# A change to a kernel

A Trainium2 kernel in raw Bass. Each change is traced through the code before it is run; then its result is given, and at the end why.

## The inputs

From the reference program:

~~~python
kernel_name = 'mk_macaron_d2_jaxref_r8_988ce7'
~~~

The reference program's inputs, by name, type and shape:

~~~text
L0_attn_x: float32 [4, 512, 128]
L0_attn_Wq: float32 [128, 128]
L0_attn_bq: float32 [128]
L0_attn_Wk: float32 [128, 128]
L0_attn_bk: float32 [128]
L0_attn_Wv: float32 [128, 128]
L0_attn_bv: float32 [128]
L0_attn_Wo: float32 [128, 128]
L0_attn_bo: float32 [128]
L0_attn_phase: float32 [16, 3]
L0_attn_threshold: float32 []
L0_attn_temperature: float32 []
L0_ffn_wqkv: float32 [2, 128, 1536]
L0_ffn_q_scale: float32 [2, 64]
L0_ffn_k_scale: float32 [2, 64]
L0_ffn_wo: float32 [2, 512, 128]
L0_ffn_ln_g: float32 [2, 128]
L0_ffn_ln_b: float32 [2, 128]
L0_ffn_w1: float32 [2, 128, 682]
L0_ffn_b1: float32 [2, 682]
L0_ffn_w2: float32 [2, 341, 128]
L0_ffn_b2: float32 [2, 128]
L1_attn_qkv_w: float32 [128, 384]
L1_attn_qkv_b: float32 [384]
L1_attn_qn_scale: float32 [8]
L1_attn_qn_bias: float32 [8]
L1_attn_kn_scale: float32 [8]
L1_attn_kn_bias: float32 [8]
L1_attn_ttt_gate: float32 [128, 512]
L1_attn_ttt_val: float32 [128, 512]
L1_attn_ttt_proj: float32 [512, 128]
L1_attn_proj_w: float32 [128, 128]
L1_attn_proj_b: float32 [128]
L1_ffn_ln_gamma: float32 [128]
L1_ffn_ln_beta: float32 [128]
L1_ffn_router_w: float32 [128, 8]
L1_ffn_gate_up_w: float32 [8, 128, 1024]
L1_ffn_down_w: float32 [8, 512, 128]
L1_ffn_shared_gate_up_w: float32 [128, 256]
L1_ffn_shared_down_w: float32 [128, 128]
~~~

## The kernel

This version passes the check below. Parts that the changes do not touch are left out, as marked.

~~~python
import numpy as np
import concourse.bass as bass
from concourse import mybir
from contextlib import ExitStack
F32 = mybir.dt.float32
BF16 = mybir.dt.bfloat16
F32R = mybir.dt.float32r
U32 = mybir.dt.uint32
I32 = mybir.dt.int32
ALU = mybir.AluOpType
ACT = mybir.ActivationFunctionType
AX = mybir.AxisListType
B, L, D = 4, 512, 128
P = 128
TPB = L // P
LN_EPS = 1e-5
DEPTH, HEADS, DH, WINDOW = 2, 8, 64, 64
INNER = HEADS * DH
# ... lines 19 to 23 left out
NCH = INNER // P
UNITS = 2 * TPB
# ... lines 26 to 38 left out
LS = 36
LN2 = float(np.log(2.0))
NBLOCKS = B * L * 2 // P + E - 1
XW = D + 1
C_ID, C_ONES, C_BEFORE, C_BLK32, C_BLK8, C_MASK = 0, 128, 256, 384, 512, 640
C_RAMP = 896
C_FULL = C_RAMP + E
C_TRI = C_FULL + 16
C_BLK = C_TRI + E * E
C_TOK = C_BLK + NBLOCKS
C_N = C_TOK + 2 * B * TPB
def shape_constants():
    c = np.zeros((P, C_N), np.float32)
    r = np.arange(P)
    c[:, C_ID:C_ID + P] = np.eye(P)
# ... lines 54 to 60 stand in the diff
    c[:, C_MASK + P:C_MASK + 2 * P] = np.where(ok, 0.0, -1e30)
    c[:, C_BEFORE:C_BEFORE + P] = r[:, None] < r[None]
    c[:, C_RAMP:C_RAMP + E] = E - np.arange(E)
    c[:, C_FULL:C_FULL + 16] = P * np.arange(16)
    e = np.arange(E)
    c[:, C_TRI:C_TRI + E * E] = (e[None] < e[:, None]).reshape(-1)
    c[:, C_BLK:C_BLK + NBLOCKS] = np.arange(NBLOCKS)
    c[:, C_TOK:C_TOK + 2 * B * TPB] = np.arange(2 * B * TPB)[None] * P + r[:, None]
    return c
def empty_slots():
    c = np.zeros((NBLOCKS * P, XW), np.float32)
    c[:, D] = 2 * B * L + np.arange(NBLOCKS * P)
    return c
def rotary_tables():
    half = np.arange(0, DH, 2, dtype=np.float32)
    inv = (np.float32(1.0) / np.float32(10000.0) ** (half / np.float32(DH))).astype(np.float32)
    t = np.arange(L, dtype=np.float32)
    fr = (t[:, None] * inv[None]).astype(np.float32).astype(np.float64)
    base = (half + np.float32(0.4 * DH)) / np.float32(1.4 * DH)
    power = (t - L // 2) / np.float32(WINDOW // 2)
# ... lines 81 to 83 left out
    return np.stack([np.tile(a, (GROUP, 1)) for a in tabs], 1).astype(np.float32)
# ... lines 85 to 88 left out
START = 1
CARRY = 512
def at(n, per, k=0):
    return n * per + k
def reuse(n, per, k, depth):
    return at(n, per, k - depth + 1 if k >= depth else 0)
def build(nc, I, out, stop=None):
    ctx = ExitStack()
    with ctx:
# ... lines 98 to 108 left out
        def s(name):
            name = carried[name][0] if name in carried else name
            if name not in sems:
                sems[name] = ctx.enter_context(nc.semaphore(name))
            return sems[name]
        def sb(name, shape, dt=F32):
            return ctx.enter_context(nc.sbuf_tensor(name, shape, dt))
        PS = ctx.enter_context(nc.psum_tensor("PS", [P, 8, 512], F32))
# ... lines 117 to 172 left out
        wqkv = carve([DEPTH, 3 * INNER])
# ... lines 174 to 181 left out
        wqkv_lo = carve([DEPTH, 3 * INNER], F32R)
# ... lines 183 to 190 left out
        def plain_wait(eng):
            eng.sem_inc(s("passed"), 1)
# ... lines 193 to 229 left out
        def product(pe, bank, weights, hi, lo, first=True, last=True):
            w_hi, w_lo = weights
            pe.matmul(bank, w_hi, hi, start=first, stop=False)
            pe.matmul(bank, w_hi, lo, start=False, stop=False)
            return pe.matmul(bank, w_lo, hi, start=False, stop=last)
        stage_memory(arena_r)
        h_hi, h_lo = carve([WINDOW + L], F32R), carve([WINDOW + L], F32R)
        wqkv_hi = carve([DEPTH, 3 * INNER], F32R)
# ... lines 238 to 252 left out
        ks = carve([NCH, WINDOW + L])
        vs = carve([2, TPB, INNER])
# ... lines 255 to 261 left out
        PAIRS = 4
        ROWS = B * DEPTH
        def of_row(f, r):
            return B * DEPTH * f + r, r // B, r % B
        def e_input(f, b):
            return first_ln[f"ffn{f}"] + max(2 * b - 1, 0)
        def e_hidden(f, r):
            return first_ln[f"ffn{f}"] + (2 * r + 2 if r < B - 1 else r + B)
        def ffn_weights():
            return [(wqkv[:, layer], wqkv_hi[:, layer], wqkv_lo[:, layer]) for layer in range(DEPTH)]
        FFN_SPLITS = DEPTH
        def pair_bank(r, j):
            return 0 if r == 0 and j % 2 else 5
        def pair_free(r, J, j):
            return J - 1 if r == 0 and j else J
        def ffn_pe(pe, f):
            def project(r, j):
                N, layer, b = of_row(f, r)
                J = at(N, PAIRS, j)
# ... lines 281 to 288 stand in the diff
                h = (h_hi[:, WINDOW:], h_lo[:, WINDOW:])
                first = (j % 2) * INNER + (j // 2) * 2 * P
                for half in range(2):
                    c = slice(first + half * P, first + half * P + P)
                    product(pe, PS[:, o + half, :], tuple(a[:, layer, c] for a in (wqkv_hi, wqkv_lo)), *h).then_inc(s("proj"), 1)
            def sums(r, j):
                J = at(of_row(f, r)[0], PAIRS, j)
                pe.wait_ge(s("sq_summed"), START + J + 1)
                pe.wait_ge(s("qk_log"), START + pair_free(r, J, j))
                pe.matmul(PS[:, pair_bank(r, j) + 2, :], blk32, t_sum[:, j % 2, :], start=True, stop=True).then_inc(s("qk_sums"), 1)
            def project_values(r, *pieces):
                N, layer, b = of_row(f, r)
                for i in pieces:
# ... lines 302 to 311 stand in the diff
                if c % 2 == 0:
                    pe.wait_ge(s("qk_scaled"), START + at(N, 2 * PAIRS, PAIRS if r and c == 0 else 2 * PAIRS))
                pe.wait_ge(s("p_exp"), START + at(N, TPB * UNITS, TPB * 2 * c))
                for par in range(2):
                    pe.matmul(PS[:, par, :], ident_b[:], mask_b[:].rearrange("p a b -> p (a b)"), start=True, stop=False,
                              skip_group_check=True)
                for t in range(TPB):
                    for half in range(2):
                        i = c // 2 * 2 + half
                        for w in range(2):
                            a = t * P + w * WINDOW
# ... lines 323 to 330 stand in the diff
                N = of_row(f, r)[0]
                pe.wait_ge(s("p_normed"), START + at(N, UNITS, u + 1))
                pe.wait_ge(s("pT_ready"), START + at(N, UNITS, u))
                for t in range(TPB):
                    tr = pe.transpose(PS[:, 2, t * P:(t + 1) * P], pn[:, u % 2, t, :], ident)
                tr.then_inc(s("pT_done"), 1)
# ... lines 337 to 344 stand in the diff
                    for w in range(2):
                        for par in range(2):
                            u = 2 * c + par
                            mm = pe.matmul(PS[DH * par:DH * par + DH, 4, t * P + w * WINDOW:t * P + (w + 1) * WINDOW],
                                           vs[:, 1 - w, t, u * DH:(u + 1) * DH], pT[:, par, t, w * WINDOW:(w + 1) * WINDOW],
                                           start=True, stop=True)
                            if (t, w) == (TPB - 1, 1):
                                mm.then_inc(s("pv_done"), 1)
            def attended(r):
                N, layer, b = of_row(f, r)
                pe.wait_ge(s("oT_ready"), START + at(N, NCH, NCH))
                pe.wait_ge(s("y_added"), START + N)
                for c in range(NCH):
                    mm = pe.matmul(PS[:, 3, :], wo[:, layer, c, :], oT[:, c, :], start=c == 0, stop=c == NCH - 1)
                mm.then_inc(s("wo_ready"), 1)
            def hidden_mean(r):
                pe.wait_ge(s("h2_ready"), START + at(of_row(f, r)[0], 2, 2))
                ln_mean(h2[:], 3)
            def hidden_variance(r):
                ln_variance(e_hidden(f, r), 3)
            def hidden_gates(r):
# ... lines 366 to 373 stand in the diff
                              stop=True).then_inc(s("ffn_proj"), 1)
            def hidden_linear(r):
                N, layer, b = of_row(f, r)
                for c, (o, n) in enumerate(HCH):
                    pe.wait_ge(s("gelu_ready"), START + at(N, 3, c + 1))
                    pe.matmul(PS[0:n, 5 + c, :], w1[:, layer, o:o + n], ln2[:], start=True, stop=True).then_inc(s("ffn_proj"), 1)
            def hidden_out(r, last_ln):
                N, layer, b = of_row(f, r)
                pe.wait_ge(s("ln_rstd_step"), START + at(last_ln, 2, 1))
                for c, (o, n) in enumerate(HCH):
                    pe.wait_ge(s("hid_ready"), START + at(N, 3, c + 1))
                    mm = pe.matmul(PS[:, 3, :], w2[0:n, layer, c, :], hid[0:n, c, :], start=c == 0, stop=c == 2)
                mm.then_inc(s("ffn_out"), 1)
            def row(r):
# ... lines 388 to 406 stand in the diff
                    ln_mean(xT[:, b_in, :], 3)
                if p is not None:
                    hidden_gates(p)
                values(r, 0)
                if b_in is not None:
                    ln_variance(e_input(f, b_in), 3)
                turned(r, 2)
                scores(r, 2)
                turned(r, 3)
                if p is not None:
                    hidden_linear(p)
                values(r, 1)
                if p is not None:
                    hidden_out(p, e_hidden(f, p) if b_in is None else e_input(f, b_in))
                def proj(j):
                    if nx is not None:
                        project(nx, j)
                def total(j):
                    if nx is not None:
                        sums(nx, j)
                proj(0)
                turned(r, 4)
                scores(r, 3)
                turned(r, 5)
                total(0)
                proj(1)
                values(r, 2)
                turned(r, 6)
                total(1)
                proj(2)
                turned(r, 7)
# ... lines 438 to 443 stand in the diff
            pe.wait_ge(s("low_by_dve"), START + FFN_SPLITS * f + 1)
            for j in range(PAIRS + 1):
                if j < PAIRS:
                    project(0, j)
# ... lines 448 to 453 stand in the diff
            hidden_mean(r)
            hidden_variance(r)
            hidden_gates(r)
            hidden_linear(r)
            hidden_out(r, e_hidden(f, r))
        def ffn_act(act, f):
            def entered(r):
                N, layer, b = of_row(f, r)
                if layer == 0:
# ... lines 463 to 469 stand in the diff
                act.wait_ge(s("sq_summed"), START + reuse(N, PAIRS, j, 2))
                for half in (1, 0):
                    if half:
                        act.wait_ge(s("proj"), START + at(N, 2 * PAIRS, 2 * j + 2))
                    else:
                        act.wait_ge(s("rot_products"), START + at(N, 4 * PAIRS, 4 * j + 2))
                    act.activation(t_sq[:, j % 2, half, :], PS[:, pair_bank(r, j) + half, :], ACT.Square).then_inc(s("qk_squared"), 1)
            def rnorm(r, j):
                N = of_row(f, r)[0]
                J = at(N, PAIRS, j)
                act.wait_ge(s("qk_sums"), START + J + 1)
                act.wait_ge(s("qk_rnorm"), START + reuse(N, PAIRS, j, 2))
                act.wait_ge(s("qk_scaled"), START + 2 * reuse(N, PAIRS, j, 2))
                act.activation(t_rn[:, j % 2, :], PS[:, pair_bank(r, j) + 2, :], ACT.Ln, bias=c_tiny, scale=2.0 ** LS).then_inc(s("qk_log"), 1)
                act.wait_ge(s("qk_log"), START + J + 1)
                act.activation(t_rn[:, j % 2, :], t_rn[:, j % 2, :], ACT.Exp, bias=c_norm, scale=-0.5).then_inc(s("qk_rnorm"), 1)
            def take_values(r, i):
# ... lines 487 to 494 stand in the diff
                act.wait_ge(s("p_normed"), START + reuse(N, UNITS, u, 2))
                for t in range(TPB):
                    act.activation(pr[:, u % 2, t, :], PS[:, u % 2, t * P:(t + 1) * P], ACT.Exp, bias=nmax[:, u % 2, t:t + 1],
                                   accum_out=psum_[:, u % 2, t:t + 1]).then_inc(s("p_exp"), 1)
            def take_heads(r, c):
                N = of_row(f, r)[0]
                act.wait_ge(s("pv_done"), START + at(N, UNITS, 2 * c + 2))
                if c == 0:
                    act.wait_ge(s("wo_ready"), START + at(N, 1))
                act.activation(oT[:, c, :], PS[:, 4, :], ACT.Copy).then_inc(s("oT_ready"), 1)
            def hidden_input(r):
                N, layer, b = of_row(f, r)
                act.wait_ge(s("wo_added"), START + at(N, 1, 1))
                act.activation(h2[64:128, 1:L], y[64:128, b, 0:L - 1], ACT.Copy).then_inc(s("h2_ready"), 1)
            def gelu(r):
                N, layer, b = of_row(f, r)
                act.wait_ge(s("qk_scaled"), START + at(min(N + 2, B * DEPTH * (f + 1)), 2 * PAIRS))
                for c, (o, n) in enumerate(HCH):
                    act.wait_ge(s("ffn_proj"), START + at(N, 6, c + 1))
                    act.activation(gl[0:n, c, :], PS[0:n, 5 + c, :], ACT.Gelu,
                                   bias=fcol[0:n, layer, 10 + c:11 + c]).then_inc(s("gelu_ready"), 1)
                act.preload_act_table_set("natural_log_exp_and_others")
            def row(r):
                p = r - 1 if r else None
                nx = r + 1 if r + 1 < ROWS else None
                b_in = nx if nx is not None and nx < B else None
                if p is not None:
                    hidden_input(p)
                take_values(r, 0)
                exponentials(r, 0)
                take_values(r, 2)
# ... lines 526 to 535 stand in the diff
                exponentials(r, 3)
                if p is not None:
                    gelu(p)
                if b_in is not None:
                    ln_rstd(e_input(f, b_in), 3)
                take_heads(r, 0)
                exponentials(r, 4)
                if nx is not None:
                    entered(nx)
                exponentials(r, 5)
                take_heads(r, 1)
                def square(j):
                    if nx is not None:
                        squares(nx, j)
                def norm(j):
                    if nx is not None:
                        rnorm(nx, j)
# ... lines 553 to 568 left out
            for w, hi, _ in weights[:1]:
                act.activation(hi, w, ACT.Copy).then_inc(s("weights_high"), 1)
            ln_act(e_input(f, 0), 3)
            entered(0)
            for w, hi, _ in weights[1:]:
                act.activation(hi, w, ACT.Copy).then_inc(s("weights_high"), 1)
            for j in range(PAIRS + 1):
                if j < PAIRS:
                    squares(0, j)
                if j:
                    rnorm(0, j - 1)
            for r in range(ROWS):
                row(r)
            r = ROWS - 1
            hidden_input(r)
            ln_act(e_hidden(f, r), 3)
            gelu(r)
        def ffn_dve(v, f):
            def entered(r):
                N, layer, b = of_row(f, r)
                if layer == 0:
# ... lines 590 to 596 stand in the diff
                                ALU.subtract).then_inc(s("h_ready"), 1)
                v.tensor_tensor(h_lo[64:128, WINDOW + 1:WINDOW + L], y[64:128, b, 0:L - 1],
                                h_hi[64:128, WINDOW + 1:WINDOW + L].bitcast(F32), ALU.subtract).then_inc(s("h_ready"), 1)
            def rotate(r, j):
                N, layer, b = of_row(f, r)
                kind = 2 * (j % 2)
                v.wait_ge(s("qk_rotated"), START + 2 * reuse(N, PAIRS, j, 2))
                for half in range(2):
                    v.wait_ge(s("proj"), START + at(N, 2 * PAIRS, 2 * j + half + 1))
                    if half:
                        v.wait_ge(s("qk_squared"), START + at(N, 2 * PAIRS, 2 * j + 1))
                    for i in range(2):
                        v.scalar_tensor_tensor(t_prod[:, j % 2, 2 * half + i, :], PS[:, pair_bank(r, j) + half, :],
                                               fcol[:, layer, kind + half:kind + half + 1], rot[:, kind + (i + half) % 2, :],
                                               ALU.mult, ALU.mult).then_inc(s("rot_products"), 1)
            def scaled(r, j):
                N = of_row(f, r)[0]
                J, c = at(N, PAIRS, j), j // 2
                v.wait_ge(s("qk_rnorm"), START + J + 1)
                if r:
                    v.wait_ge(s("scores_ready"), START + at(N, UNITS, GROUP * c + GROUP - UNITS))
                for half in range(2):
                    v.wait_ge(s("qk_rotated"), START + 2 * J + half + 1)
                    dst = ks[:, 2 * c + half, WINDOW:] if j % 2 else qs[:, 2 * c + half, :]
                    v.scalar_tensor_tensor(dst, t_rn[:, j % 2, :], 1e12, t_rot[:, j % 2, half, :], ALU.min,
                                           ALU.mult).then_inc(s("qk_scaled"), 1)
            def take_values(r, i):
# ... lines 624 to 631 stand in the diff
                v.wait_ge(s("p_exp"), START + at(N, TPB * UNITS, TPB * (u - 1) if u >= 2 else 0))
                v.tensor_reduce(nmax[:, u % 2, :], PS[:, u % 2, :].rearrange("p (a b) -> p a b", a=TPB), AX.X,
                                ALU.max, negate=True).then_inc(s("nmax_ready"), 1)
            def inverse(r, u):
                N = of_row(f, r)[0]
                v.wait_ge(s("p_exp"), START + at(N, TPB * UNITS, TPB * u + TPB))
                v.wait_ge(s("p_normed"), START + reuse(N, UNITS, u, 2))
                v.reciprocal(pinv[:, u % 2, :], psum_[:, u % 2, :]).then_inc(s("pinv_ready"), 1)
            def take_turned(r, u):
                N = of_row(f, r)[0]
                v.wait_ge(s("pT_done"), START + at(N, UNITS, u + 1))
                v.wait_ge(s("pv_done"), START + reuse(N, UNITS, u, 2))
                v.tensor_copy(pT[:, u % 2, :, :].rearrange("p a b -> p (a b)"), PS[:, 2, :]).then_inc(s("pT_ready"), 1)
            def attended(r):
                N, layer, b = of_row(f, r)
# ... lines 647 to 650 left out
            def hidden_centre(r):
                v.wait_ge(s("h2_ready"), START + at(of_row(f, r)[0], 2, 2))
                ln_centre(h2[:], e_hidden(f, r), 3)
            def hidden_scale(r):
                N, layer, b = of_row(f, r)
                ln_scale(e_hidden(f, r), fcol[:, layer, 4:5], fcol[:, layer, 5:6], ln2)
            def hidden(r):
                N, layer, b = of_row(f, r)
                for c, (o, n) in enumerate(HCH):
                    v.wait_ge(s("ffn_proj"), START + at(N, 6, 4 + c))
                    v.scalar_tensor_tensor(hid[0:n, c, :], PS[0:n, 5 + c, :], fcol[0:n, layer, 7 + c:8 + c],
                                           gl[0:n, c, :], ALU.add, ALU.mult).then_inc(s("hid_ready"), 1)
            def added(r):
                N, layer, b = of_row(f, r)
                v.wait_ge(s("ffn_out"), START + at(N, 1, 1))
                v.scalar_tensor_tensor(y[:, b, :], PS[:, 3, :], fcol[:, layer, 6:7], y[:, b, :], ALU.add,
                                       ALU.add).then_inc(s("y_added"), 1)
                if layer == DEPTH - 1:
                    v.wait_ge(s("y_added"), START + at(N, 1, 1))
                    v.scalar_tensor_tensor(xT[:, b, :], y[:, b, :], 0.5, xT[:, b, :], ALU.mult, ALU.add).then_inc(s("x_ready"), 1)
            def row(r):
                p = r - 1 if r else None
                nx = r + 1 if r + 1 < ROWS else None
                b_in = nx if nx is not None and nx < B else None
                maxima(r, 0)
                take_values(r, 1)
                maxima(r, 1)
                if p is not None:
                    hidden_centre(p)
                take_values(r, 3)
                inverse(r, 0)
# ... lines 682 to 693 stand in the diff
                inverse(r, 3)
                take_turned(r, 2)
                maxima(r, 4)
                maxima(r, 5)
                take_turned(r, 3)
                if b_in is not None:
                    ln_scale(e_input(f, b_in), c_one, c_zero, y[:, b_in, :])
                if p is not None:
                    hidden(p)
                if nx is not None:
                    entered(nx)
                inverse(r, 4)
                if p is not None:
                    added(p)
                inverse(r, 5)
                def rotated(j):
                    if nx is not None:
                        rotate(nx, j)
                def scale(j):
                    if nx is not None:
                        scaled(nx, j)
# ... lines 715 to 742 left out
            for j in range(PAIRS + 1):
                if j < PAIRS:
# ... lines 745 to 755 left out
        def ffn_pool(g, f):
            def rotated(r, j):
                if r == ROWS:
                    return
                N = of_row(f, r)[0]
                J = at(N, PAIRS, j)
                g.wait_ge(s("qk_squared"), START + 2 * J + 2)
                g.wait_ge(s("qk_sums"), START + reuse(N, PAIRS, j, 2))
                g.tensor_tensor(t_sum[:, j % 2, :], t_sq[:, j % 2, 0, :], t_sq[:, j % 2, 1, :], ALU.add).then_inc(s("sq_summed"), 1)
                g.wait_ge(s("qk_scaled"), START + 2 * reuse(N, PAIRS, j, 2))
                g.wait_ge(s("rot_products"), START + 4 * J + 3)
                g.tensor_tensor(t_rot[:, j % 2, 0, :], t_prod[:, j % 2, 0, :], t_prod[:, j % 2, 2, :], ALU.subtract).then_inc(s("qk_rotated"), 1)
                g.wait_ge(s("rot_products"), START + 4 * J + 4)
                g.tensor_tensor(t_rot[:, j % 2, 1, :], t_prod[:, j % 2, 1, :], t_prod[:, j % 2, 3, :], ALU.add).then_inc(s("qk_rotated"), 1)
            def normalised(r, u):
                N = of_row(f, r)[0]
                g.wait_ge(s("pinv_ready"), START + at(N, UNITS, u + 1))
# ... lines 773 to 782 stand in the diff
                rotated(r + 1, 1)
                normalised(r, 7)
                rotated(r + 1, 2)
                rotated(r + 1, 3)
        def ffn_zero_pads(g, f):
            g.wait_ge(s("x_ready"), START + x_of(f"ffn{f}"))
            if f == 0:
# ... lines 790 to 800 stand in the diff
        m_k = carve([MF, L])
        m_t = carve([6, L])
        ang, turns, ang_f, sc = (carve([8]) for _ in range(4))
        turns_i = turns.bitcast(I32)
        phase = carve([8])
        def load_sync(sp):
            sp.dma_start(phase[0:NH, :], I["phase"]).then_inc(s("phase_loaded"), 16)
            sp.dma_start(pos[0:NH, :, :], I["pos"]).then_inc(s("phase_loaded"), 16)
            for name, dst in (("acol", acol), ("aw", aw), ("bv_row", bv_row)):
                sp.dma_start(dst[:], I[name]).then_inc(s("attn_loaded"), 16)
            for name, dst in (("xT", xT[:]), ("con", con[:]), ("fcol", fcol[:]), ("wqkv", wqkv), ("rot", rot)):
                sp.dma_start(dst, I[name]).then_inc(s("first_loads"), 16)
            sp.dma_start(wo, I["wo"]).then_inc(s("ffn_loaded"), 16)
            sp.dma_start(w1, I["w1"]).then_inc(s("ffn_loaded"), 16)
# ... lines 815 to 1040 left out
        def attn_sync(sp):
# ... lines 1042 to 1044 left out
            def load_head(i, hp, copied=None):
                h = i * HEADS_PER_PASS + hp
                if copied is not None:
# ... lines 1048 to 1051 left out
            def load_mask_factors(i, hp, copied=None):
                h = i * HEADS_PER_PASS + hp
                if copied is not None:
# ... lines 1055 to 1108 left out
        def attn_pe(pe):
            pe.wait_ge(s("a_biased"), START + 2 * B)
            pe.wait_ge(s("a_values"), START + B + 2)
            def scored(i, st):
# ... lines 1113 to 1115 left out
                for t in range(TPB):
                    pe.wait_ge(s("a_exp"), START + at(i, TPB * STEPS, TPB * (st - 1) + t + 1) if st or type(i) is not int or i else START)
# ... lines 1118 to 1126 left out
            def turned(i, st):
                for t in range(TPB):
                    if t % 2 == 0:
                        pe.wait_ge(s("a_masked"), START + at(i, 2 * STEPS, 2 * st + t // 2 + 1))
                    pe.wait_ge(s("ppT_ready"), START + at(i, TPB * STEPS, TPB * st + t - 1) if st or t or type(i) is not int else START)
# ... lines 1132 to 1145 left out
        def attn_act(act):
            act.wait_ge(s("mask_rows"), START + 2)
            def scored(i, st):
                for t in range(TPB):
                    if t == 0:
                        act.wait_ge(s("a_nmax"), START + at(i, STEPS, st + 1))
                        if st >= 2 or type(i) is not int or i:
# ... lines 1153 to 1163 left out
            def values(i, st):
# ... lines 1165 to 1168 left out
                act.activation(o_sb[:, hp, b, :], PS[:, 6, 0:P], ACT.Copy).then_inc(s("o_copied"), 1)
            act.preload_act_table_set("natural_log_exp_and_others")
            stepping(act, scored, quarter, values, nothing)
        def attn_dve(v):
            v.wait_ge(s("a_values"), START + B + 2)
            v.wait_ge(s("mask_rows"), START + 2)
            def scored(i, st):
                v.wait_ge(s("a_scores"), START + at(i, TPB * STEPS, TPB * (st + 1)))
                v.wait_ge(s("a_exp"), START + at(i, TPB * STEPS, TPB * (st - 1)) if st or type(i) is not int or i else START)
                v.tensor_reduce(a_nmax[:, st % 2, :], PS[:, 0:TPB, :], AX.X, ALU.max, negate=True).then_inc(s("a_nmax"), 1)
            def quarter(i, q):
                hp, tile = q // TPB, q % TPB
                v.wait_ge(s("mask_arg"), START + at(i, STEPS, q + 1))
                if q >= 2 * B or type(i) is not int or i:
# ... lines 1183 to 1185 left out
            def turned(i, st):
                hp, b = st // B, st % B
                v.wait_ge(s("a_pv"), START + at(i, STEPS, st))
                if b == 0:
                    h = i * HEADS_PER_PASS + hp
                    plain_wait(v)
# ... lines 1192 to 1197 left out
        def attn_pool(g):
            for b in range(B):
                split_parts(g, b, 1, "a_split_k")
            with g.Fori(0, PASSES) as i:
                for st in range(STEPS):
# ... lines 1203 to 1205 left out
                    for half in range(2):
                        g.wait_ge(s("a_exp"), START + at(i, TPB * STEPS, TPB * st + 2 * half + 2))
                        a = pp[:, st % 2, 2 * half:2 * half + 2, :]
                        g.tensor_tensor(a, a, mk[:, hp, 2 * half:2 * half + 2, :], ALU.mult).then_inc(s("a_masked"), 1)
# ... lines 1210 to 1292 left out
        def split_high(act, m):
            for e in range(E + 1):
                if e < E and e % 4 == 0:
                    act.wait_ge(s(f"experts{e // 4}_loaded"), START + 128 * (m + 1))
                for w, hi, _ in split_weights(e):
                    act.activation(hi, w, ACT.Copy).then_inc(s("weights_high"), 1)
# ... lines 1299 to 1303 left out
        def moe_pe(pe, m):
# ... lines 1305 to 1338 left out
            pe.matmul(PS[:, 0, 0:NT * E], before_b, flat, start=True, stop=False, skip_group_check=True)
            for i in range(NT - 1):
                dst = PS[:, 0, (i + 1) * E:NT * E].rearrange("p (a b) -> p a b", b=E)
                mm = pe.matmul(dst, ones_b, picks[:, i, :].unsqueeze(1).broadcast_to([P, NT - 1 - i, E]), start=False,
                               stop=i == NT - 2, skip_group_check=True)
# ... lines 1344 to 1347 left out
            def sh_proj(b):
# ... lines 1349 to 1351 left out
                product(pe, PS[:, o, :], (sgu_hi[:, 0:FS], sgu_lo[:, 0:FS]), m_hi, m_lo).then_inc(s("unit_proj"), 1)
                pe.wait_ge(s("unit_hidden"), CARRY + shared(m, max(b - 1, 0)))
                product(pe, PS[:, o + 1, :], (sgu_hi[:, FS:2 * FS], sgu_lo[:, FS:2 * FS]), m_hi, m_lo).then_inc(s("unit_proj"), 1)
            def sh_down(b):
                pe.wait_ge(s("unit_low"), CARRY + shared(m, b) + 1)
                pe.wait_ge(s("unit_out"), CARRY + shared(m, max(b - 1, 0)))
                product(pe, PS[:, 4 + b % 2, :], (sdn_hi, sdn_lo), *SH_HIDDEN[b % 2]).then_inc(s("unit_down"), 1)
# ... lines 1359 to 1373 left out
            def proj(j, e):
                hi, lo = xh[:, j % 4, :], xl[:, j % 4, :]
                pe.wait_ge(s("unit_in_low"), CARRY + upto(m, j + 1))
                for half, (name, old) in enumerate((("unit_clipped", 2), ("unit_hidden", 2))):
                    c = slice(half * F, (half + 1) * F)
                    w_hi, w_lo = (w[:, bass.ds(e, 1), c].rearrange("p a b -> p (a b)") for w in (gu_hi, gu_lo))
                    bank = PS[:, 2 * half + j % 2, :]
# ... lines 1381 to 1390 left out
            def down(j, e):
# ... lines 1392 to 1394 left out
                for c in range(FCH):
                    w = dn2[:, bass.ds(e, 1), c, :, :].rearrange("p a b c -> p (a b c)")
                    for i, h in enumerate((hT_hi, hT_lo)):
                        mm = pe.matmul(PS[:, 6, o:o + 2 * D], h[:, j % 2, c, :], w, start=c + i == 0,
                                       stop=c == FCH - 1 and i == 1, skip_group_check=True)
# ... lines 1400 to 1420 left out
        def moe_act(act, m):
            act.wait_ge(s("x_ready"), START + x_of(f"moe{m}"))
            def tokens(b):
                act.wait_ge(s("tokens_turned"), CARRY + b + B * m + 1)
                act.activation(xt[:, b * TPB:(b + 1) * TPB, 0, 0:D], PS[:, 1 + b, :].rearrange("p (a b) -> p a b", a=TPB),
                               ACT.Copy).then_inc(s("tokens_act"), 1)
# ... lines 1427 to 1453 left out
            def sh_input(b):
                act.wait_ge(s("unit_proj"), CARRY + 2 * shared(m, b))
                act.activation(m_hi, m_next[:, b, :], ACT.Copy).then_inc(s("unit_in_high"), 1)
            def sh_high(b):
                act.wait_ge(s("unit_hidden"), CARRY + shared(m, b) + 1)
                act.wait_ge(s("unit_down"), CARRY + shared(m, max(b - 1, 0)))
                act.activation(SH_HIDDEN[b % 2][0], hh[:, b % 2, :], ACT.Copy).then_inc(s("unit_high"), 1)
# ... lines 1461 to 1470 left out
            def turned_in(j):
                act.wait_ge(s("xin_turned"), CARRY + at(m, NBLK, j + 1))
                act.wait_ge(s("unit_proj"), CARRY + 2 * upto_reuse(m, j, 4))
                act.activation(xh[:, j % 4, :], PS[:, 7, (j % 4) * P:(j % 4 + 1) * P], ACT.Copy).then_inc(s("unit_in_high"), 1)
            turned_in(0)
            turned_in(1)
            for u in range(NBLK + 2):
# ... lines 1478 to 1483 left out
                if u >= 2:
# ... lines 1485 to 1487 left out
                    act.activation(hT_hi[:, j % 2, :, :].rearrange("p a b -> p (a b)"), PS[:, 4 + j % 2, :],
                                   ACT.Copy).then_inc(s("unit_high"), 1)
# ... lines 1490 to 1826 left out
        def ttt_proj_dve(v):
# ... lines 1828 to 1856 left out
            def keys(b):
# ... lines 1858 to 1869 left out
            keys(0)
            centre(3)
            values(2)
            keys(1)
# ... lines 1874 to 1876 left out
            keys(2)
            heads(3)
            keys(3)
# ... lines 1880 to 1945 left out
        def grad_act(act, step):
            with act.Fori(0, B) as b:
                n = b + B * step
                for t in range(TPB + 1):
# ... lines 1950 to 1954 left out
                    if t >= 1:
# ... lines 1956 to 1958 left out
                        act.activation(hT[:, :, (t - 1) * P:t * P], PS[:, 4, :].rearrange("p (a b) -> p a b", a=4),
                                       ACT.Copy).then_inc(s("hT_ready"), 1)
                act.wait_ge(s("dp_turned"), START + n + 1)
                act.wait_ge(s("grads"), START + at(n, 2))
                act.activation(dp_tok.rearrange("p a b -> p (a b)"), PS[:, 4, :], ACT.Copy).then_inc(s("dp_tok_ready"), 1)
# ... lines 1964 to 1997 left out
        def grad_pool(g, step):
            with g.Fori(0, B) as b:
# ... lines 2000 to 2002 left out
                plain_wait(g)
# ... lines 2004 to 2012 left out
                plain_wait(g)
# ... lines 2014 to 2044 left out
        def ns_act(act, step):
# ... lines 2046 to 2056 left out
            for j in range(3):
                act.wait_ge(s("ns_T0"), START + v3 + j + 1)
                act.activation(XT[j].rearrange("p a b -> p (a b)"), PS[:, 3 + j, :], ACT.Copy).then_inc(s("ns_T0_copied"), 1)
            with act.Fori(0, NS_ITERS) as it:
                n = it + NS_ITERS * step
                for j in range(3):
                    act.wait_ge(s("ns_A"), START + at(n, 3, j + 1))
                    act.activation(A_s[j], PS[:, j, 0:P], ACT.Copy).then_inc(s("ns_A_copied"), 1)
                for j in range(3):
                    act.wait_ge(s("ns_XTB"), START + at(n, 3, j + 1))
                    act.activation(XT[j].rearrange("p a b -> p (a b)"), PS[:, 6 + j % 2, :], ACT.Copy).then_inc(s("ns_XT"), 1)
# ... lines 2068 to 2114 left out
        def apply_act(act):
            with act.Fori(0, B) as b:
# ... lines 2117 to 2122 left out
                act.activation(dp, PS[:, 4, :], ACT.Copy).then_inc(s("q_down_copied"), 1)
# ... lines 2124 to 2143 left out
                attn_proj_sync(sp)
                attn_sync(sp)
            for m in range(2):
                if f"moe{m}" in run:
                    load_experts(sp, m)
                    moe_sync(sp, m)
            sp.wait_ge(s("x_ready"), START + B * len(STAGES))
            sp.dma_start(out, xT[:]).then_inc(s("out_stored"), 16)
            sp.wait_ge(s("out_stored"), START + 16)
            sp.wait_ge(s("mask_stored"), START + 32)
        @block.tensor
        def _(pe):
            pe.wait_ge(s("consts"), START + 7)
            for st in run:
                if st[:3] == "ffn":
# ... lines 2159 to 2165 stand in the diff
                    attn_pe(pe)
                    attn_out_pe(pe)
                elif st[:3] == "moe":
                    moe_pe(pe, int(st[3]))
                else:
                    ttt_proj_pe(pe)
                    for step in range(TTT_STEPS):
                        grad_pe(pe, step)
                        ns_pe(pe, step)
                    apply_pe(pe)
        @block.scalar
        def _(act):
            load_act(act)
            for st in run:
# ... lines 2180 to 2186 stand in the diff
                    attn_act(act)
                    attn_out_act(act)
                elif st[:3] == "moe":
                    moe_act(act, int(st[3]))
                else:
                    ttt_proj_act(act)
                    for step in range(TTT_STEPS):
                        grad_act(act, step)
                        ns_act(act, step)
                    apply_act(act)
        @block.vector
        def _(v):
            load_dve(v)
            for st in run:
                if st[:3] == "ffn":
# ... lines 2202 to 2208 stand in the diff
                    attn_dve(v)
                    attn_out_dve(v)
                elif st[:3] == "moe":
                    v.wait_ge(s("late_loads"), START + 208)
                    moe_dve(v, int(st[3]))
                else:
                    ttt_proj_dve(v)
                    for step in range(TTT_STEPS):
                        grad_dve(v, step)
                        ns_dve(v, step)
                    apply_dve(v)
        @block.gpsimd
        def _(g):
            for name in sorted(set(sems) - {"x_scattered", "y_scattered"}):
                g.sem_inc(sems[name], START)
# ... lines 2224 to 2240 left out
def _layouts(i):
    f = lambda a: np.ascontiguousarray(np.asarray(a))
    cols = lambda *v: f(np.stack(v, -1))
    two = lambda a: np.concatenate([a, a], -1)
# ... lines 2245 to 2247 left out
    qk = wqkv[:, :, :2 * INNER].reshape(DEPTH, D, 2, HEADS // GROUP, GROUP, 2, HALF).transpose(0, 1, 2, 3, 5, 4, 6)
    wqkv = np.concatenate([qk.reshape(DEPTH, D, 2 * INNER), wqkv[:, :, 2 * INNER:]], -1)
# ... lines 2250 to 2253 left out
    qs, ks = g["L0_ffn_q_scale"], g["L0_ffn_k_scale"]
    fc = np.zeros((P, DEPTH, 16), wqkv.dtype)
    vecs = [four(a[..., i:i + HALF]) for a in (qs, ks) for i in (0, HALF)] + [g["L0_ffn_ln_g"], g["L0_ffn_ln_b"], g["L0_ffn_b2"]]
# ... lines 2257 to 2299 left out
~~~

## The check

Each version is built for the chip and then run in the instruction-level simulator with its race detector on. The run must end, and the outputs must be finite and agree with the reference within bounds. A version can fail by a data race, a semaphore race, a deadlock, NaN or inf, wrong values, a read of memory that it has not written, or a refusal by the build. The simulator fills memory that was never written with NaN and refuses most reads of bytes that still belong to an earlier tile.

## Change 1, to the kernel above

~~~diff
--- before.py
+++ after.py
@@ -54,7 +54,8 @@
     c[:, C_ONES:C_ONES + P] = 1.0
     c[:, C_BLK32:C_BLK32 + P] = (r[:, None] // HALF == r[None] // HALF)
     c[:, C_BLK8:C_BLK8 + P] = (r[:, None] // HD == r[None] // HD)
-    i, j = r[:, None] % WINDOW, r[None]
+    i = r[:, None] % WINDOW
+    j = np.where(r[:, None] < WINDOW, (r[None] + WINDOW) % P, r[None])
     ok = (j >= i) & (j <= i + WINDOW)
     first = ok & ((r[:, None] >= WINDOW) | (j >= WINDOW))
     c[:, C_MASK:C_MASK + P] = np.where(first, 0.0, -1e30)
@@ -281,8 +282,8 @@
                 o = pair_bank(r, j)
                 if j == 0:
                     pe.wait_ge(s("h_ready"), START + at(N, 4, 4))
-                    pe.wait_ge(s("v_act"), START + at(N, TPB))
-                    pe.wait_ge(s("v_dve"), START + at(N, TPB))
+                    pe.wait_ge(s("v_act"), START + at(N, TPB // 2))
+                    pe.wait_ge(s("v_dve"), START + at(N, TPB // 2))
                     pe.wait_ge(s("hid_ready"), START + at(N - 1 if r else N, 3))
                 pe.wait_ge(s("rot_products"), START + 4 * pair_free(r, J, j))
                 pe.wait_ge(s("qk_squared"), START + 2 * pair_free(r, J, j))
@@ -302,10 +303,12 @@
                     if i == 0:
                         pe.wait_ge(s("rot_products"), START + at(N, 4 * PAIRS, 4 * PAIRS))
                         pe.wait_ge(s("qk_squared"), START + at(N, 2 * PAIRS, 2 * PAIRS))
-                    off = WINDOW + (i % TPB) * P if i < TPB else (i % TPB) * P
-                    if i >= 2:
-                        pe.wait_ge(s("v_act" if i % 2 == 0 else "v_dve"), START + at(N, TPB, i // 2))
-                    product(pe, PS[:, 5 + i % 2, :], (h_hi[:, off:off + P], h_lo[:, off:off + P]), wqkv_hi[:, layer, 2 * INNER:],
+                    if i == 2:
+                        pe.wait_ge(s("qk_log"), START + at(N, PAIRS, PAIRS))
+                    if i == 3:
+                        pe.wait_ge(s("v_act"), START + at(N, TPB // 2, 1))
+                    off = WINDOW + i * P
+                    product(pe, PS[:, 5 + i % 3, :], (h_hi[:, off:off + P], h_lo[:, off:off + P]), wqkv_hi[:, layer, 2 * INNER:],
                             wqkv_lo[:, layer, 2 * INNER:]).then_inc(s("v_proj"), 1)
             def scores(r, c):
                 N = of_row(f, r)[0]
@@ -323,8 +326,11 @@
                             for par in range(2):
                                 h = HALF * (2 * (c % 2) + par)
                                 h = slice(h, h + HALF)
+                                keys = ks[h, i, a:a + 2 * WINDOW]
+                                if w == 0:
+                                    keys = keys.rearrange("p (a b) -> p a b", a=2)[:, ::-1, :]
                                 mm = pe.matmul(PS[w * WINDOW:(w + 1) * WINDOW, par, t * P:(t + 1) * P], qs[h, i, a:a + WINDOW],
-                                               ks[h, i, a:a + 2 * WINDOW], start=False, stop=half == 1, skip_group_check=True)
+                                               keys, start=False, stop=half == 1, skip_group_check=True)
                                 if (t, half, w) == (TPB - 1, 1, 1):
                                     mm.then_inc(s("scores_ready"), 1)
             def turned(r, u):
@@ -337,8 +343,7 @@
             def values(r, c):
                 N = of_row(f, r)[0]
                 if c == 0:
-                    pe.wait_ge(s("v_act"), START + at(N, TPB, TPB))
-                    pe.wait_ge(s("v_dve"), START + at(N, TPB, TPB))
+                    pe.wait_ge(s("v_shifted"), START + at(N, 2 * TPB - 1, 2 * TPB - 1))
                 pe.wait_ge(s("pT_ready"), START + at(N, UNITS, 2 * c + 2))
                 pe.wait_ge(s("oT_ready"), START + at(N, NCH, c))
                 for t in range(TPB):
@@ -366,8 +371,8 @@
                 N, layer, b = of_row(f, r)
                 pe.wait_ge(s("ln_done"), START + e_hidden(f, r) + 1)
                 if r + 1 < ROWS:
-                    pe.wait_ge(s("v_act"), START + at(N + 1, TPB, TPB))
-                    pe.wait_ge(s("v_dve"), START + at(N + 1, TPB, TPB))
+                    pe.wait_ge(s("v_act"), START + at(N + 1, TPB // 2, TPB // 2))
+                    pe.wait_ge(s("v_dve"), START + at(N + 1, TPB // 2, TPB // 2))
                     pe.wait_ge(s("qk_log"), START + at(N + 1, PAIRS, PAIRS))
                 for c, (o, n) in enumerate(HCH):
                     pe.matmul(PS[0:n, 5 + c, :], w1[:, layer, HID + o:HID + o + n], ln2[:], start=True,
@@ -388,19 +393,15 @@
                 p = r - 1 if r else None
                 nx = r + 1 if r + 1 < ROWS else None
                 b_in = nx if nx is not None and nx < B else None
-                scores(r, 0)
                 project_values(r, 0, 1, 2)
                 if p is not None:
                     hidden_mean(p)
-                project_values(r, 3, 4)
+                project_values(r, 3)
                 if p is not None:
                     hidden_variance(p)
-                project_values(r, 5)
                 turned(r, 0)
                 scores(r, 1)
-                project_values(r, 6)
                 turned(r, 1)
-                project_values(r, 7)
                 if b_in is not None:
                     if p is not None:
                         pe.wait_ge(s("ln_rstd_step"), START + at(e_hidden(f, p), 2, 1))
@@ -438,6 +439,8 @@
                 total(2)
                 values(r, 3)
                 proj(3)
+                if nx is not None:
+                    scores(nx, 0)
                 total(3)
                 attended(r)
             ln_pe(xT[:, 0, :], e_input(f, 0), 3, 3)
@@ -448,6 +451,7 @@
                 if j:
                     sums(0, j - 1)
             pe.wait_ge(s("low_by_dve"), START + FFN_SPLITS * (f + 1))
+            scores(0, 0)
             for r in range(ROWS):
                 row(r)
             r = ROWS - 1
@@ -463,7 +467,7 @@
                     act.wait_ge(s("ln_done"), START + e_input(f, b) + 1)
                 else:
                     act.wait_ge(s("y_added"), START + at(N, 1, -3))
-                act.wait_ge(s("v_proj"), START + at(N, 2 * TPB))
+                act.wait_ge(s("v_proj"), START + at(N, TPB))
                 act.activation(h_hi[64:128, WINDOW + 1:WINDOW + L], y[64:128, b, 0:L - 1], ACT.Copy).then_inc(s("h_ready"), 1)
             def squares(r, j):
                 N = of_row(f, r)[0]
@@ -487,8 +491,8 @@
                 N = of_row(f, r)[0]
                 if i == 0:
                     act.wait_ge(s("pv_done"), START + at(N, UNITS))
-                act.wait_ge(s("v_proj"), START + at(N, 2 * TPB, i + 1))
-                act.activation(vs[:, i // TPB, i % TPB, :], PS[:, 5, :], ACT.Copy).then_inc(s("v_act"), 1)
+                act.wait_ge(s("v_proj"), START + at(N, TPB, i + 1))
+                act.activation(vs[:, 0, i, :], PS[:, 5 + i % 3, :], ACT.Copy).then_inc(s("v_act"), 1)
             def exponentials(r, u):
                 N = of_row(f, r)[0]
                 act.wait_ge(s("nmax_ready"), START + at(N, UNITS, u + 1))
@@ -526,10 +530,8 @@
                 if p is not None:
                     ln_square(e_hidden(f, p))
                 exponentials(r, 1)
-                take_values(r, 4)
                 if p is not None:
                     ln_rstd(e_hidden(f, p), 3)
-                take_values(r, 6)
                 exponentials(r, 2)
                 if b_in is not None:
                     ln_square(e_input(f, b_in))
@@ -590,7 +592,7 @@
                     v.wait_ge(s("ln_done"), START + e_input(f, b) + 1)
                 else:
                     v.wait_ge(s("y_added"), START + at(N, 1, -3))
-                v.wait_ge(s("v_proj"), START + at(N, 2 * TPB))
+                v.wait_ge(s("v_proj"), START + at(N, TPB))
                 v.tensor_copy(h_hi[0:64, WINDOW:], y[0:64, b, :]).then_inc(s("h_ready"), 1)
                 v.wait_ge(s("h_ready"), START + at(N, 4, 2))
                 v.tensor_tensor(h_lo[0:64, WINDOW:], y[0:64, b, :], h_hi[0:64, WINDOW:].bitcast(F32),
@@ -624,8 +626,8 @@
                 N = of_row(f, r)[0]
                 if i == 1:
                     v.wait_ge(s("pv_done"), START + at(N, UNITS))
-                v.wait_ge(s("v_proj"), START + at(N, 2 * TPB, i + 1))
-                v.tensor_copy(vs[:, i // TPB, i % TPB, :], PS[:, 6, :]).then_inc(s("v_dve"), 1)
+                v.wait_ge(s("v_proj"), START + at(N, TPB, i + 1))
+                v.tensor_copy(vs[:, 0, i, :], PS[:, 5 + i % 3, :]).then_inc(s("v_dve"), 1)
             def maxima(r, u):
                 N = of_row(f, r)[0]
                 v.wait_ge(s("scores_ready"), START + at(N, UNITS, u + 1))
@@ -682,12 +684,10 @@
                 inverse(r, 1)
                 if p is not None:
                     hidden_scale(p)
-                take_values(r, 5)
                 take_turned(r, 0)
                 maxima(r, 2)
                 maxima(r, 3)
                 take_turned(r, 1)
-                take_values(r, 7)
                 if b_in is not None:
                     ln_centre(xT[:, b_in, :], e_input(f, b_in), 3)
                 inverse(r, 2)
@@ -773,10 +773,36 @@
                 g.wait_ge(s("pT_done"), START + reuse(N, UNITS, u, 2))
                 g.tensor_tensor(pn[:, u % 2, :, :], pr[:, u % 2, :, :],
                                 pinv[:, u % 2, :].unsqueeze(2).broadcast_to([P, TPB, P]), ALU.mult).then_inc(s("p_normed"), 1)
+            def shifted(r, i):
+                N = of_row(f, r)[0]
+                V = at(N, 2 * TPB - 1)
+                if i == 0:
+                    g.wait_ge(s("pv_done"), START + at(N, UNITS))
+                    g.wait_ge(s("p_normed"), START + at(N, UNITS))
+                    g.wait_ge(s("qk_rotated"), START + at(N, 2 * PAIRS, 2 * PAIRS))
+                else:
+                    g.wait_ge(s("v_shifted"), START + V + 2 * i)
+                if i == 2:
+                    g.wait_ge(s("p_normed"), START + at(N, UNITS, 2))
+                g.wait_ge(s("v_dve" if i % 2 else "v_act"), START + at(N, TPB // 2, i // 2 + 1))
+                plain_wait(g)
+                g.tensor_copy(vs[0:WINDOW, 1, i, :], vs[0:WINDOW, 0, i, :]).then_inc(s("v_shifted"), 1)
+                if i < TPB - 1:
+                    g.wait_ge(s("v_shifted"), START + V + 2 * i + 1)
+                    plain_wait(g)
+                    g.tensor_copy(vs[WINDOW:P, 1, i + 1, :], vs[WINDOW:P, 0, i, :]).then_inc(s("v_shifted"), 1)
             for j in range(PAIRS):
                 rotated(0, j)
             for r in range(ROWS):
-                for u in range(6):
+                shifted(r, 0)
+                shifted(r, 1)
+                g.wait_ge(s("v_shifted"), START + at(of_row(f, r)[0], 2 * TPB - 1, 4))
+                normalised(r, 0)
+                normalised(r, 1)
+                shifted(r, 2)
+                shifted(r, 3)
+                g.wait_ge(s("v_shifted"), START + at(of_row(f, r)[0], 2 * TPB - 1, 2 * TPB - 1))
+                for u in range(2, 6):
                     normalised(r, u)
                 rotated(r + 1, 0)
                 normalised(r, 6)
@@ -790,11 +816,14 @@
                 g.wait_ge(s("mask_stored"), START + 32)
             zeros = t_sq[:, 0, 0, 0:WINDOW + 1]
             g.memset(zeros, 0.0).then_inc(s("pads_zero"), 1)
-            g.wait_ge(s("pads_zero"), START + 5 * f + 1)
+            g.wait_ge(s("pads_zero"), START + 6 * f + 1)
             for h in (h_hi, h_lo):
                 g.tensor_copy(h[:, 0:WINDOW + 1], zeros).then_inc(s("pads_zero"), 1)
             g.memset(ks[:, :, 0:WINDOW], 0.0).then_inc(s("pads_zero"), 1)
             g.memset(h2[:, 0:1], 0.0).then_inc(s("pads_zero"), 1)
+            g.wait_ge(s("pads_zero"), START + 6 * f + 5)
+            g.memset(vs[WINDOW:P, 1, 0, :], 0.0).then_inc(s("pads_zero"), 1)
+            g.wait_ge(s("pads_zero"), START + 6 * f + 6)
         stage_memory()
         pos = carve([4, L])
         m_q = carve([MF, L])
@@ -2159,7 +2188,7 @@
                     f = int(st[3])
                     pe.wait_ge(s("x_ready"), START + x_of(st))
                     pe.wait_ge(s("ffn_loaded"), START + 48)
-                    pe.wait_ge(s("pads_zero"), START + 5 * (f + 1))
+                    pe.wait_ge(s("pads_zero"), START + 6 * (f + 1))
                     ffn_pe(pe, f)
                 elif st == "attn":
                     attn_proj_pe(pe)
@@ -2180,7 +2209,7 @@
                 if st[:3] == "ffn":
                     f = int(st[3])
                     act.wait_ge(s("x_ready"), START + x_of(st))
-                    act.wait_ge(s("pads_zero"), START + 5 * (f + 1))
+                    act.wait_ge(s("pads_zero"), START + 6 * (f + 1))
                     ffn_act(act, f)
                 elif st == "attn":
                     attn_proj_act(act)
@@ -2202,7 +2231,7 @@
                     f = int(st[3])
                     v.wait_ge(s("x_ready"), START + x_of(st))
                     v.wait_ge(s("mask_stored"), START + 32)
-                    v.wait_ge(s("pads_zero"), START + 5 * (f + 1))
+                    v.wait_ge(s("pads_zero"), START + 6 * (f + 1))
                     ffn_dve(v, f)
                 elif st == "attn":
                     attn_proj_dve(v)
~~~

### Trace

1. The hunks in order.
- `shape_constants`: the mask column order for rows below 64.
- `project`: v_act and v_dve counts fall from 4 to 2 per row.
- `project_values`: four pieces, banks 5, 6, 7, 5, with new waits on qk_log and v_act.
- `scores`: for w=0 the two 64-column key halves are swapped.
- `values`: waits on v_shifted, 7 per row.
- `hidden_gates`: new counts.
- PE `row`: pieces 4 to 7 go, and `scores(nx, 0)` moves into the previous row. `scores(0, 0)` stands before the loop.
- ACT and DVE: `entered`, `take_values` and the row lists.
- Pool: `shifted`, copying `vs[:,0]` to `vs[:,1]`, and the loop order.
- Pads: a sixth increment for `vs[64:128,1,0]`, with the 6f counts in PE, ACT and DVE.

2. Mask against keys. `ks` has 64 pad columns, so padded column c is token c-64. With t=1, w=0, a=128, the padded columns 128..255 are tokens 64..191. Reversing the outer half gives tokens 128..191, then 64..127. The mask's j for column 0 of a row below 64 is 64, and for column 64 it is 0. Columns 0..63 therefore carry j=64..127, the later half, and they match. For w=1 nothing is swapped and j is the column. `first` tests j>=64 on the permuted j, so at t=0 it hides columns 64..127, which are the pad keys.

3. Values against probabilities. For w=0, `values` reads `vs[:,1,t]`. Rows 0..63 must be tokens 128t..128t+63, and `vs[0:WINDOW, 1, i, :]` is copied from `vs[0:WINDOW, 0, i, :]`, the same tokens, since `off = WINDOW + i * P`. Rows 64..127 must be tokens 128t-64..128t-1. `vs[WINDOW:P, 1, i + 1, :]` comes from `vs[WINDOW:P, 0, i, :]`; for i=0 that is tokens 64..127, placed at t=1. At t=3 it is i=2, tokens 320..383, which is right. At t=0 the rows are the memset zeros, as the zero pad of h formerly produced. No copy writes them later.

4. v_shifted counts, V=7N. i=0 gives V+1, waits V+1, gives V+2. i=1 waits V+2, gives V+3, waits V+3, gives V+4. The loop waits V+4. i=2 waits V+4 and gives V+5 and V+6. i=3 waits V+6 and gives V+7. PE waits `at(N, 2 * TPB - 1, 2 * TPB - 1)` = 7N+7. The name is first used in PE code, before the Pool block iterates over `sems`, so it receives START.

5. Can a Pool copy read before the producer? i=0 waits v_act 2N+1 (piece 0), i=1 v_dve 2N+1 (piece 1), i=2 v_act 2N+2, i=3 v_dve 2N+2. ACT takes pieces 0 and 2, DVE 1 and 3, so each threshold names its piece. Can a copy overwrite what PE still reads? i=0 waits pv_done 8N. Can the next row's `take_values` overwrite `vs[:,0]` under a Pool read? It waits for pv_done of the whole row, and those matmuls waited for V+7. Closed through that chain.

6. PSUM banks 5 to 7. Piece 0 waits for all rot_products and qk_squared of the row, the readers of banks 5 and 6. Bank 7 held the pair sums, and piece 2 waits qk_log 4N+4. Piece 3 returns to bank 5 after v_act 2N+1, ACT's read of piece 0. The next row's `project` at j=0 waits v_act 2(N+1), v_dve 2(N+1) and the hid_ready of the gates issued within this row. `hidden_gates` for p waits for all of row p+1: v_act, v_dve and qk_log. The Trainium skill page on PSUM makes two engines on one bank and quadrant an error; each handover here has its wait.

7. Moved scores. `scores(nx, 0)` writes banks 0 and 1 after p_exp 32N, every exponential of the previous row, which follow their maxima. It needs qk_scaled 8N+4: pairs 0 and 1, which fill `qs` and `ks` chunks 0 and 1, exactly those that c=0 and c=1 read. At r=0 the wait is 8N+8, so the odd pairs' use of banks 0 to 2 is over. Each row still yields 8 scores_ready, in the same order.

8. Can that move deadlock? PE stands at `scores(nx, 0)` before `total(3)`. All exponentials are finished, since `turned(r, 7)` waited for p_normed 8. Scale 1 needs rnorm 1, whose sums come before or with `total(1)`, already issued, and rotated pair 1 from Pool. ACT's `rnorm` for j=3 itself waits qk_scaled 2(4N+2), so scale 1 cannot lie behind norm 3. Whether DVE does `attended` before `scale(1)` lies in left-out lines; nothing printed shows a cycle.

9. Start of a row, r=1. PE issues pieces 0, 1, 2. DVE takes the maximum of unit 0, then piece 1; ACT takes piece 0, then exp 0, then piece 2. Pool needs only pieces 0 and 1 before `normalised(r, 0)`. PE's piece 3 follows `hidden_mean(p)`, whose h2 inputs do not wait for Pool's shift. DVE takes piece 3 after `hidden_centre(p)`, then inverse 0. `hidden_variance` needs `ln_square`, which ACT reaches after piece 2. `turned(r, 0)` then needs normalised 0, which is free. `shifted(r, 2)` needs pieces 2 and 3, both produced before turned 0. No cycle appears. The last row has `nx` None and adds no scores.

10. Pads. Increments are 1+2+1+1+1=6; the internal waits 6f+1, 6f+5 and 6f+6 fit, and the three engine waits use 6(f+1). The new memset follows the same x_ready (and, for f=0, mask_stored) waits as the `ks` memset. Who last used the bytes of `vs` in the previous stage is left out.

11. Operands. Pool copies and the memset are fp32 SBUF with partitions 0..63 or 64..127 on both sides, with no PSUM. Both forms stay on the Q7 cores' own partitions. The swapped keys are a moving operand [32, 2, 64] with an outer step of -64 elements inside the partition, 128 columns into 128 output columns. Dim 0 still steps one partition, as the skill's SBUF page requires. Whether the builder compares the 2-D output with the 3-D operand cannot be told from the code; the element counts agree.

12. `entered` waits v_proj 4N, all four pieces of the previous row, before h is overwritten. The count matches four increments per row.

13. The algebra agrees in steps 2 and 3 and the counts in steps 4 to 6. The riskiest new access is Pool's read of `vs[:,0]` and write of `vs[:,1]`. It is closed by the `v_dve`/`v_act` wait, by pv_done 8N, and by PE's v_shifted wait. Small residues are the reversed operand in the builder and the unseen DVE order. The forecast is a pass.

Verdict before the run: it passes the check (chance of passing: 82 in 100).

### Result

The version passed the check. It also gave the right result on a Trainium2 chip.

## Why change 1 passed

A near version failed with a data race:

~~~text
RaceCondition: Serialization hazard (Pool instruction with Q7 core 4 writing SBUF partitions 64-79 then Pool instruction with Q7 core 0 writing SBUF partitions 64-79): the earlier instruction is Pool instruction #9 and engine Pool is only synchronized with Pool instructions through #5 when the current instruction issues; two Q7 cores both reading, or both writing, the same 16 SBUF partitions at the same time can corrupt data and hang the Pool engine (seen on trn2 hardware). Make the Pool engine wait for the earlier instruction's completion before it issues the current one.
Earlier instruction:
[cut]
~~~

From that version to this one:

~~~diff
--- before.py
+++ after.py
@@ -780,4 +780,9 @@
                     g.wait_ge(s("pv_done"), START + at(N, UNITS))
                     g.wait_ge(s("p_normed"), START + at(N, UNITS))
+                    g.wait_ge(s("qk_rotated"), START + at(N, 2 * PAIRS, 2 * PAIRS))
+                else:
+                    g.wait_ge(s("v_shifted"), START + V + 2 * i)
+                if i == 2:
+                    g.wait_ge(s("p_normed"), START + at(N, UNITS, 2))
                 g.wait_ge(s("v_dve" if i % 2 else "v_act"), START + at(N, TPB // 2, i // 2 + 1))
                 plain_wait(g)
@@ -792,8 +797,10 @@
                 shifted(r, 0)
                 shifted(r, 1)
+                g.wait_ge(s("v_shifted"), START + at(of_row(f, r)[0], 2 * TPB - 1, 4))
                 normalised(r, 0)
                 normalised(r, 1)
                 shifted(r, 2)
                 shifted(r, 3)
+                g.wait_ge(s("v_shifted"), START + at(of_row(f, r)[0], 2 * TPB - 1, 2 * TPB - 1))
                 for u in range(2, 6):
                     normalised(r, u)
@@ -815,4 +822,5 @@
             g.memset(ks[:, :, 0:WINDOW], 0.0).then_inc(s("pads_zero"), 1)
             g.memset(h2[:, 0:1], 0.0).then_inc(s("pads_zero"), 1)
+            g.wait_ge(s("pads_zero"), START + 6 * f + 5)
             g.memset(vs[WINDOW:P, 1, 0, :], 0.0).then_inc(s("pads_zero"), 1)
             g.wait_ge(s("pads_zero"), START + 6 * f + 6)
~~~

The easiest place to break was Pool itself. Q7 cores are counted from the operand's start partition (a settled rule). So in `vs[WINDOW:P, ...]` core 0 writes partitions 64-79, while in a full 128-partition operand core 4 does. Queue order does not separate the cores, as the Trainium skill's GPSIMD page says.

The near version's message shows that pair of writes: Pool #9 by core 4, then core 0, with Pool synchronised only through #5. The message does not name the lines. Likely #5 is the `zeros` memset, #6 and #7 the two `h` copies, #8 the `ks` memset and #9 the `h2` memset. That is four instructions after #5, with only `zeros` awaited. The next is `g.memset(vs[WINDOW:P, 1, 0, :], 0.0)`. The line that keeps it right is `g.wait_ge(s("pads_zero"), START + 6 * f + 5)`; all five earlier pad increments must have arrived.

The same rule applies where full-width `normalised` follows the copies that start at partition 64: `v_shifted` 7N+4 and 7N+7 stand before it. Those places come from the code; no run shows each failing alone.

The mask and key swap, value tokens and PSUM handovers also agree.

The trace in hindsight. The forecast was right. Steps 2 to 6 settled the algebra and handovers, but the main Pool risk was never tested. Step 11 is false: "Both forms stay on the Q7 cores' own partitions". An operand starting at 64 gives core 0 partitions 64-79, which belong to core 4 in a full-width operand. Step 13 is false in "The riskiest new access is Pool's read of `vs[:,0]` and write of `vs[:,1]`", closed by producer and PE waits; the near run failed on cores changing partitions. Step 9 is inexact in "`shifted(r, 2)` needs pieces 2 and 3": by its `v_act` wait it needs piece 2 only, and piece 3 is for `shifted(r, 3)`; its conclusion stands. Steps 4 and 10 counted 7N+4, 7N+7 and 6f+5 correctly without saying what they guard. Step 8 rested on left-out DVE lines, step 10 on the left-out last use of `vs`, and step 11 left the builder's shape rule open; the result settles these for this version.

To carry over. When a change adds Pool operands that start at a partition other than 0, map each Q7 core from that start and check that Pool waits for completion between them and neighbouring Pool operands that put another core on the same 16 partitions, in both directions.
